# A change to a kernel

A Trainium2 kernel in Tile. Each change is traced through the code before it is run; then its result is given, and at the end why.

## The inputs

From the reference program:

~~~python
kernel_name = 'mk_seq_preln_d1_jaxref_r4_aba6a8'
~~~

The reference program's inputs, by name, type and shape:

~~~text
L0_attn_x: float32 [8, 1024, 256]
L0_attn_gamma: float32 [256]
L0_attn_Wq: float32 [256, 1024]
L0_attn_Wkv: float32 [256, 2048]
L0_attn_W_bilinear: float32 [16, 64, 64]
L0_attn_Wo: float32 [1024, 256]
L0_ffn_ln1_g: float32 [256]
L0_ffn_ln1_b: float32 [256]
L0_ffn_w1: float32 [1024, 256]
L0_ffn_b1: float32 [1024]
L0_ffn_ln2_g: float32 [1024]
L0_ffn_ln2_b: float32 [1024]
L0_ffn_w2: float32 [256, 1024]
L0_ffn_b2: float32 [256]
~~~

## The kernel

This version passes the check below. Lines that stand in the diff are not repeated here, as marked.

~~~python
# ... lines 1 to 4 stand in the diff
from concourse import mybir
from concourse.masks import make_identity
from concourse._compat import with_exitstack
F32 = mybir.dt.float32
F16 = mybir.dt.float16
BF16 = mybir.dt.bfloat16
AF = mybir.ActivationFunctionType
ALU = mybir.AluOpType
AX = mybir.AxisListType
ET = mybir.EngineType
PSUM = bass.MemoryType.PSUM
DRAM = bass.MemoryType.DRAM
P = 128
EPS = 1e-5
# ... lines 19 to 47 stand in the diff
    nc = tc.nc
    NB, S, D = x.shape
    INNER = Wq.shape[1]
    HID = w1.shape[0]
    NT = S // P
    NK = D // P
    NP = INNER // P
# ... lines 55 to 102 stand in the diff
    nc.vector.tensor_scalar(gq, gcol, SW / 8.0, None, ALU.mult)
    gk = const.tile([P, NK], F32, name="gk")
    nc.vector.tensor_scalar(gk, gcol, SW, None, ALU.mult)
    wqkv = const.tile([P, 2, NK, 3 * INNER], F16, name="wqkv")
    def load_w(src, c0, dst0, g):
        for k in range(NK):
            t = big("wld")
            nc.sync.dma_start(t, src[k * P:(k + 1) * P, c0:c0 + 1024])
            hi = wqkv[:, 0, k, dst0:dst0 + 1024]
            nc.scalar.activation(hi, t, AF.Copy, scale=g[:, k:k + 1])
            nc.vector.scalar_tensor_tensor(wqkv[:, 1, k, dst0:dst0 + 1024], t, g[:, k:k + 1], hi, ALU.mult, ALU.subtract)
    load_w(Wkv, 0, INNER, gk)
    load_w(Wq, 0, 0, gq)
    load_w(Wkv, INNER, 2 * INNER, gk)
    cosS = const.tile([P, S], F32, name="cosS")
    nc.sync.dma_start(cosS, cos_t)
    sinS = const.tile([P, S], F32, name="sinS")
    nc.sync.dma_start(sinS, sin_t)
    wb = const.tile([P, 2, NP, P], F16, name="wb")
    tb = big("tb").rearrange("p (a e) -> p a e", a=NP)
    nc.gpsimd.memset(tb, 0.0)
    for h in range(2):
        nc.sync.dma_start(tb[64 * h:64 * h + 64, :, 64 * h:64 * h + 64],
                          Wb[h::2].rearrange("a d e -> d a e"))
    nc.scalar.activation(wb[:, 0], tb, AF.Copy, scale=SB)
    nc.vector.scalar_tensor_tensor(wb[:, 1], tb, SB, wb[:, 0], ALU.mult, ALU.subtract)
    QH = [const.tile([P, 2, S], F16, name=f"QH{i}") for i in range(2)]
    QL = [const.tile([65, 2, S], F16, name=f"QL{i}") for i in range(2)]
    KH = [const.tile([P, 2, S], F16, name=f"KH{i}") for i in range(2)]
    KL = [const.tile([65, 2, S], F16, name=f"KL{i}") for i in range(2)]
    V = [const.tile([P, NT, 2, 129], F16, name=f"V{i}") for i in range(2)]
# ... lines 134 to 187 stand in the diff
                for h in range(2):
                    r = slice(64 * h, 64 * h + 64)
# ... lines 190 to 292 stand in the diff
        t = big("wold").rearrange("p (a d) -> p a d", d=D)
        nc.sync.dma_start(t, Wo[half * 512:half * 512 + 512].rearrange("(a p) d -> p a d", p=P))
        hi = wo[:, 0, half * 4:half * 4 + 4]
        nc.scalar.activation(hi, t, AF.Copy, scale=SW)
        nc.vector.scalar_tensor_tensor(wo[:, 1, half * 4:half * 4 + 4], t, SW, hi, ALU.mult, ALU.subtract)
    def bcast_row(name, v):
# ... lines 299 to 305 stand in the diff
        for half in range(2):
            t = big("tern")
            nc.sync.dma_start(t, rearr(w, half))
            nc.vector.tensor_reduce(parts[:, half:half + 1], t, AX.X, ALU.add, apply_absolute_value=True)
            halves.append(t)
        tot = mm_bank()
        nc.tensor.matmul(tot[:, 0:2], ones_sq, parts, start=True, stop=True)
        inv = scl[:, 2 * idx:2 * idx + 1]
        sc = scl[:, 2 * idx + 1:2 * idx + 2]
# ... lines 315 to 511 stand in the diff
def _rope_constants(n, d):
    theta = (np.float32(1.0) / np.float32(10000.0) ** (np.arange(0, d, 2, dtype=np.float32) / np.float32(d))).astype(np.float32)
    freqs = np.arange(n, dtype=np.float32)[:, None] * theta[None, :]
    emb = np.concatenate([freqs, freqs], axis=-1).astype(np.float64)
    sign = np.where(np.arange(d) % 2 == 0, -1.0, 1.0)
    cos = np.cos(emb).astype(np.float32).T * np.float32(1.0 / SW)
    sin = (np.sin(emb) * sign[None, :]).astype(np.float32).T
    return np.ascontiguousarray(np.tile(cos, (2, 1))), np.ascontiguousarray(np.tile(sin, (2, 1)))
def kernel(**inputs):
    import concourse.bacc as bacc
    from concourse.bass_utils import run_bass_kernel_spmd
    nc = bacc.Bacc("TRN2", target_bir_lowering=False, num_devices=1)
    arrays, args = {}, []
    for name in _INS:
        a = np.ascontiguousarray(inputs[name])
        arrays[f"in_{name}"] = a
        args.append(nc.dram_tensor(f"in_{name}", a.shape, mybir.dt.from_np(a.dtype), kind="ExternalInput").ap())
    shape = arrays["in_L0_attn_x"].shape
    cos, sin = _rope_constants(shape[1], arrays["in_L0_attn_W_bilinear"].shape[1])
    for name, a in (("in_cos", cos), ("in_sin", sin)):
        arrays[name] = a
        args.append(nc.dram_tensor(name, a.shape, F32, kind="ExternalInput").ap())
    args.append(nc.dram_tensor("out_0", shape, F32, kind="ExternalOutput").ap())
    with tile.TileContext(nc) as tc:
        encoder(tc, *args)
    r = run_bass_kernel_spmd(nc, [arrays], core_ids=[0])
    return r.results[0]["out_0"]
~~~

## The check

Each version is built for the chip and then run in the instruction-level simulator with its race detector on. The run must end, and the outputs must be finite and agree with the reference within bounds. A version can fail by a data race, a semaphore race, a deadlock, NaN or inf, wrong values, a read of memory that it has not written, or a refusal by the build. The simulator fills memory that was never written with NaN and refuses most reads of bytes that still belong to an earlier tile. Tile gives a tile its slot at its first write; tiles of one tag take their slots in the order in which the code first writes them, while other ready work may be reordered; a deadlock over slots is found when the kernel is built.

## Change 1, to the kernel above

~~~diff
--- before.py
+++ after.py
@@ -1,4 +1,5 @@
 from contextlib import ExitStack
+from functools import partial
 import numpy as np
 import concourse.bass as bass
 import concourse.tile as tile
@@ -19,29 +20,32 @@
 MAGIC = 12582912.0
 SW = 64.0
 SB = 16.0
-LAG = 2
-class Work:
-    def __init__(self):
-        self.units = []
-        self.cost = 0.0
-        self.credit = 0.0
-    def add(self, cost, fn, slot=0):
-        self.units.append((cost, fn, slot))
-        self.cost += cost
-    def fill(self, ns, slot):
-        self.credit += ns
-        while self.units and self.units[0][0] * 0.5 <= self.credit and self.units[0][2] <= slot:
-            cost, fn, _ = self.units.pop(0)
-            self.credit -= cost
-            self.cost -= cost
-            fn()
-        if not self.units:
-            self.credit = 0.0
-    def drain(self):
-        while self.units:
-            cost, fn, _ = self.units.pop(0)
-            fn()
-        self.cost = self.credit = 0.0
+ORDER = (("av", 4), ("t", 1), ("lo", 2), ("hi", 0), ("row", 1), ("norm", 4), ("f", 0), ("F", 0), ("low", 2),
+         ("out", 4), ("misc", 0))
+COPY_DVE = (5, 6)
+PLAN = {
+    0: "n.load r.k0",
+    1: "r.k1",
+    2: "n.stats P.f10",
+    3: "r.kA P.f11",
+    4: "p.loads r.kB P.g r.v0",
+    5: "r.kC r.v1",
+    6: "P.gs r.q0",
+    7: "P.us r.q1",
+    8: "P.ul p.wo0",
+    9: "r.qA p.wo1",
+    10: "r.qB p.wo2",
+    11: "r.qC p.st r.b0",
+    12: "n.norm p.z r.b1",
+    13: "p.h P.f20",
+    14: "n.low P.f21",
+    15: "P.f22",
+}
+MANUAL = None
+HP = 100
+PB = 4
+PL = 3
+DVE_SLOTS = (2, 3, 8, 9)
 @with_exitstack
 def encoder(ctx: ExitStack, tc: tile.TileContext, x, gamma, Wq, Wkv, Wb, Wo,
             ln1_g, ln1_b, w1, b1, ln2_g, ln2_b, w2, b2, cos_t, sin_t, out):
@@ -55,48 +59,76 @@
     NH = HID // P
     HW = 512
     const = ctx.enter_context(tc.tile_pool(name="const", bufs=1))
-    work = ctx.enter_context(tc.tile_pool(name="work", bufs=1))
-    psS = ctx.enter_context(tc.tile_pool(name="psS", bufs=2, space=PSUM))
-    psm = ctx.enter_context(tc.tile_pool(name="psm", bufs=1, space=PSUM))
     dram = ctx.enter_context(tc.tile_pool(name="dram", bufs=1, space=DRAM))
-    ctx.enter_context(tc.manual_schedule(engines={ET.PE}))
+    main = ctx.enter_context(ExitStack())
+    work = main.enter_context(tc.tile_pool(name="work", bufs=1))
+    psS = main.enter_context(tc.tile_pool(name="psS", bufs=3, space=PSUM))
+    psm = main.enter_context(tc.tile_pool(name="psm", bufs=1, space=PSUM))
+    if MANUAL:
+        main.enter_context(tc.manual_schedule(engines=MANUAL))
     def mm_bank(dtype=F32):
         if dtype == F32:
-            return psm.tile([P, HW], F32, tag="mm", name="mm", bufs=2)
-        return psm.tile([P, 2 * HW], F16, tag="mm", name="mm16", bufs=2)
+            return psm.tile([P, HW], F32, tag="mm", name="mm", bufs=1)
+        return psm.tile([P, 2 * HW], F16, tag="mm", name="mm16", bufs=1)
     def big(name):
         return work.tile([P, 1024], F32, tag="big", name=name, bufs=3)
+    pav = psm.tile([P, HW], F32, name="pav")
+    av4 = pav[:, 0:260].rearrange("p (j d) -> p j d", d=65)
+    trh = pav[:, 320:384].bitcast(F16)
+    row = pav[0:1, 384:512]
     ident = const.tile([P, P], F16, name="ident")
     make_identity(nc, ident)
-    nhalf = const.tile([P, 1], F32, name="nhalf")
+    nhalf = const.tile([P, 2], F32, name="nhalf")
     nc.gpsimd.memset(nhalf, -0.5)
     ones_sq = const.tile([P, P], F32, name="ones_sq")
     nc.gpsimd.memset(ones_sq, 1.0)
+    def rstd(mv, scale, bias, pool):
+        k = mv.shape[1]
+        r = pool.tile([P, k], F32, tag="r", name="r", bufs=4)
+        rsqrt(r, mv[:, :, 1], scale, bias)
+        nm = pool.tile([P, k], F32, tag="nm", name="nm", bufs=4)
+        nc.gpsimd.tensor_tensor(nm, mv[:, :, 0], r, ALU.mult)
+        nc.gpsimd.tensor_scalar(nm, nm, -1.0, None, ALU.mult)
+        return r, nm
     def rsqrt(dst, src, scale, bias):
         nc.gpsimd.tensor_scalar(dst, src, scale, bias, ALU.mult, ALU.add)
-        nc.gpsimd.tensor_tensor(dst, dst, nhalf, ALU.pow)
+        nc.gpsimd.tensor_tensor(dst, dst, nhalf[:, 0:dst.shape[1]], ALU.pow)
     xnT_of = {}
     def xnT(b):
         if b not in xnT_of:
             xnT_of[b] = work.tile([P, 2 * NK, S], F16, tag="xnT", name="xnT", bufs=2)
         return xnT_of[b]
     def pre(b, t):
-        xt = work.tile([P, D], F32, tag="xt", name="xt", bufs=2)
-        nc.sync.dma_start(xt, x[b, t * P:(t + 1) * P, :])
-        st = work.tile([P, 6], F32, tag="st", name="st", bufs=2)
-        nc.vector.bn_stats(st, xt)
-        mv = work.tile([P, 2], F32, tag="mv", name="mv", bufs=2)
-        nc.vector.bn_aggr(mv, st)
-        r = work.tile([P, 1], F32, tag="r", name="r", bufs=2)
-        rsqrt(r, mv[:, 1:2], 1.0 + EPS, EPS * EPS)
-        z = work.tile([P, D], F32, tag="z", name="z", bufs=2)
-        nc.vector.tensor_scalar(z, xt, mv[:, 0:1], r, ALU.subtract, ALU.mult)
-        zs = work.tile([P, 2, D], F16, tag="zs", name="zs", bufs=2)
-        nc.scalar.copy(zs[:, 0, :], z)
-        nc.vector.tensor_tensor(zs[:, 1, :], z, zs[:, 0, :], ALU.subtract)
-        nc.sync.dma_start_transpose(xnT(b)[:, :, t * P:(t + 1) * P], zs.rearrange("p a d -> p (a d)"))
-    for t in range(NT):
-        pre(0, t)
+        d = {}
+        def load():
+            d["x"] = work.tile([P, 2, D], F32, tag="xt", name="xt", bufs=1)
+            nc.sync.dma_start(d["x"], x[b, t * P:(t + 2) * P, :].rearrange("(a p) d -> p a d", p=P))
+        def stats():
+            st = work.tile([P, 2, 6], F32, tag="st", name="st", bufs=2)
+            mv = d["mv"] = work.tile([P, 2, 2], F32, tag="mv", name="mv", bufs=2)
+            for a in range(2):
+                nc.vector.bn_stats(st[:, a, :], d["x"][:, a, :])
+            for a in range(2):
+                nc.vector.bn_aggr(mv[:, a, :], st[:, a, :])
+            d["r"], d["nm"] = rstd(mv, 1.0 + EPS, EPS * EPS, work)
+        def norm():
+            z = d["x"]
+            for a in range(2):
+                nc.scalar.activation(z[:, a, :], z[:, a, :], AF.Identity, bias=d["nm"][:, a:a + 1],
+                                     scale=d["r"][:, a:a + 1])
+            zs = d["zs"] = work.tile([P, 2, 2, D], F16, tag="zs", name="zs", bufs=1)
+            nc.scalar.copy(zs[:, :, 0, :], z)
+        def low():
+            zs = d["zs"]
+            nc.vector.tensor_tensor(zs[:, :, 1, :], d["x"], zs[:, :, 0, :], ALU.subtract)
+            for a in range(2):
+                nc.sync.dma_start_transpose(xnT(b)[:, :, (t + a) * P:(t + a + 1) * P],
+                                            zs[:, a].rearrange("p a d -> p (a d)"))
+        return dict(load=load, stats=stats, norm=norm, low=low)
+    for t in range(0, NT, 2):
+        u = pre(0, t)
+        for k in ("load", "stats", "norm", "low"):
+            u[k]()
     gcol = const.tile([P, NK], F32, name="gcol")
     nc.sync.dma_start(gcol, gamma.rearrange("(k p) -> p k", p=P))
     gq = const.tile([P, NK], F32, name="gq")
@@ -134,54 +166,64 @@
     for i in range(2):
         nc.gpsimd.memset(KL[i][64:65], -1.0)
         nc.gpsimd.memset(V[i][:, :, :, 64:65], 1.0)
-    def prep(W, b, hp, i):
+    def prep(b, hp, i):
         xT = xnT_of[b]
         tmp = {}
-        def proj(kind, half):
+        def proj(kind, half, part):
             c0 = (0 if kind == "q" else INNER) + hp * P
             cols = slice(half * HW, half * HW + HW)
+            if part == 0:
+                tmp["mm"] = mm_bank()
+            mm = tmp["mm"]
+            ops = [(wi, xi, k) for wi, xi in ((0, 0), (1, 0), (0, 1)) for k in range(NK)]
+            for n in ((0, 1), (2, 3, 4, 5))[part]:
+                wi, xi, k = ops[n]
+                nc.tensor.matmul(mm, wqkv[:, wi, k, c0:c0 + P], xT[:, xi * NK + k, cols],
+                                 start=n == 0, stop=n == len(ops) - 1)
+            if part == 0:
+                return
             if half == 0:
-                tmp[kind, "s"] = work.tile([P, S], F32, tag="qs", name="qs", bufs=1)
-                tmp[kind, "t"] = work.tile([P, S], F32, tag="qt", name="qt", bufs=1)
-            mm = mm_bank()
-            n = 0
-            for k in range(NK):
-                for wi, xi in ((0, 0), (1, 0), (0, 1)):
-                    nc.tensor.matmul(mm, wqkv[:, wi, k, c0:c0 + P], xT[:, xi * NK + k, cols],
-                                     start=n == 0, stop=n == 3 * NK - 1)
-                    n += 1
-            nc.scalar.activation(tmp[kind, "s"][:, cols], mm, AF.Copy, scale=1.0 / SW)
-            nc.vector.tensor_tensor(tmp[kind, "t"][:, cols], mm, cosS[:, cols], ALU.mult)
+                tmp["s"] = work.tile([P, S], F32, tag="qs", name="qs", bufs=1)
+                tmp["t"] = work.tile([P, S], F32, tag="qt", name="qt", bufs=1)
+            nc.scalar.activation(tmp["s"][:, cols], mm, AF.Copy, scale=1.0 / SW)
+            nc.vector.tensor_tensor(tmp["t"][:, cols], mm, cosS[:, cols], ALU.mult)
             if half == 1:
-                rope(kind)
-        def rope(kind):
-            s, t = tmp[kind, "s"], tmp[kind, "t"]
-            sw = work.tile([P, S], F32, tag="qw", name="qw", bufs=1)
-            sv = s.rearrange("(a two) n -> a two n", two=2)
-            wv = sw.rearrange("(a two) n -> a two n", two=2)
-            nc.sync.dma_start(wv[:, 0, :], sv[:, 1, :])
-            nc.sync.dma_start(wv[:, 1, :], sv[:, 0, :])
-            nc.gpsimd.tensor_tensor(sw, sw, sinS, ALU.mult)
-            nc.vector.tensor_tensor(t, t, sw, ALU.add)
-            hi = work.tile([P, S], F16, tag="rhi", name="rhi", bufs=2)
-            nc.scalar.copy(hi, t)
-            lo = work.tile([P, S], F16, tag="rlo", name="rlo", bufs=2)
-            nc.vector.tensor_tensor(lo, t, hi, ALU.subtract)
-            tmp[kind, "hi"], tmp[kind, "lo"] = hi, lo
+                sw = tmp["w"] = work.tile([P, S], F32, tag="qw", name="qw", bufs=1)
+                sv = tmp["s"].rearrange("(a two) n -> a two n", two=2)
+                wv = sw.rearrange("(a two) n -> a two n", two=2)
+                nc.sync.dma_start(wv[:, 0, :], sv[:, 1, :])
+                nc.sync.dma_start(wv[:, 1, :], sv[:, 0, :])
+        def rope_a(kind):
+            nc.gpsimd.tensor_tensor(tmp["w"], tmp["w"], sinS, ALU.mult)
+        def rope_b(kind):
+            t = tmp["t"]
+            nc.vector.tensor_tensor(t, t, tmp["w"], ALU.add)
+            tmp[kind, "hi"] = work.tile([P, S], F16, tag="rhi", name="rhi", bufs=2)
+            nc.scalar.copy(tmp[kind, "hi"], t)
+        def rope_c(kind):
+            hi = tmp[kind, "hi"]
+            lo = tmp[kind, "lo"] = work.tile([P, S], F16, tag="rlo", name="rlo", bufs=2)
+            nc.vector.tensor_tensor(lo, tmp["t"], hi, ALU.subtract)
             if kind == "q":
                 for h in range(2):
                     r = slice(64 * h, 64 * h + 64)
                     nc.sync.dma_start(QH[i][0:64, h, :], hi[r])
                     nc.sync.dma_start(QH[i][64:128, h, :], lo[r])
                     nc.sync.dma_start(QL[i][0:64, h, :], hi[r])
-        def bil(half):
+        def bil(half, part):
             cols = slice(half * HW, half * HW + HW)
+            if part == 0:
+                tmp["mm"] = mm_bank()
+            mm = tmp["mm"]
+            ops = ((0, "hi"), (1, "hi"), (0, "lo"))
+            for n in ((0,), (1, 2))[part]:
+                nc.tensor.matmul(mm, wb[:, ops[n][0], hp, :], tmp["k", ops[n][1]][:, cols],
+                                 start=n == 0, stop=n == 2)
+            if part == 0:
+                return
             if half == 0:
                 tmp["kh"] = work.tile([P, S], F16, tag="kth", name="kth", bufs=1)
                 tmp["kl"] = work.tile([P, S], F16, tag="ktl", name="ktl", bufs=1)
-            mm = mm_bank()
-            for n, (wi, src) in enumerate(((0, "hi"), (1, "hi"), (0, "lo"))):
-                nc.tensor.matmul(mm, wb[:, wi, hp, :], tmp["k", src][:, cols], start=n == 0, stop=n == 2)
             nc.scalar.activation(tmp["kh"][:, cols], mm, AF.Copy, scale=1.0 / SB)
             nc.vector.scalar_tensor_tensor(tmp["kl"][:, cols], mm, 1.0 / SB, tmp["kh"][:, cols], ALU.mult, ALU.subtract)
             if half == 1:
@@ -190,103 +232,114 @@
                     nc.sync.dma_start(KH[i][0:64, h, :], tmp["kh"][r])
                     nc.sync.dma_start(KH[i][64:128, h, :], tmp["kh"][r])
                     nc.sync.dma_start(KL[i][0:64, h, :], tmp["kl"][r])
-        def vproj(half):
+        def vproj(half, part):
             c0 = 2 * INNER + hp * P
-            mm = mm_bank().rearrange("p (t c) -> p t c", c=P)
-            for tt in range(4):
+            if part == 0:
+                tmp["mm"] = mm_bank().rearrange("p (t c) -> p t c", c=P)
+            mm = tmp["mm"]
+            ops = [(wi, xi, k) for wi, xi in ((0, 0), (1, 0), (0, 1)) for k in range(NK)]
+            for tt in ((0, 1), (2, 3))[part]:
                 t = half * 4 + tt
-                n = 0
-                for k in range(NK):
-                    for wi, xi in ((0, 0), (1, 0), (0, 1)):
-                        nc.tensor.matmul(mm[:, tt, :], xT[:, xi * NK + k, t * P:(t + 1) * P],
-                                         wqkv[:, wi, k, c0:c0 + P], start=n == 0, stop=n == 3 * NK - 1)
-                        n += 1
+                for n, (wi, xi, k) in enumerate(ops):
+                    nc.tensor.matmul(mm[:, tt, :], xT[:, xi * NK + k, t * P:(t + 1) * P],
+                                     wqkv[:, wi, k, c0:c0 + P], start=n == 0, stop=n == len(ops) - 1)
+            if part == 0:
+                return
             src = mm.rearrange("p t (h d) -> p t h d", h=2)
             dh = V[i][:, half * 4:half * 4 + 4, :, 0:64]
             dl = V[i][:, half * 4:half * 4 + 4, :, 65:129]
             for h in range(2):
                 nc.scalar.activation(dh[:, :, h], src[:, :, h], AF.Copy, scale=1.0 / SW)
                 nc.vector.scalar_tensor_tensor(dl[:, :, h], src[:, :, h], 1.0 / SW, dh[:, :, h], ALU.mult, ALU.subtract)
-        return dict(
-            k0=lambda: proj("k", 0), k1=lambda: proj("k", 1),
-            q0=lambda: proj("q", 0), q1=lambda: proj("q", 1),
-            v0=lambda: vproj(0), v1=lambda: vproj(1),
-            b0=lambda: bil(0), b1=lambda: bil(1))
+        fill = {}
+        for half in range(2):
+            fill[f"k{half}"] = partial(proj, "k", half)
+            fill[f"q{half}"] = partial(proj, "q", half)
+            fill[f"v{half}"] = partial(vproj, half)
+            fill[f"b{half}"] = partial(bil, half)
+        return fill, dict(
+            kA=partial(rope_a, "k"), kB=partial(rope_b, "k"), kC=partial(rope_c, "k"),
+            qA=partial(rope_a, "q"), qB=partial(rope_b, "q"), qC=partial(rope_c, "q"))
     osc = [dram.tile([S, 2, INNER], F16, name=f"osc{i}") for i in range(2)]
     state = {}
-    chunk_no = [0]
-    def a_hi(c):
-        d = dict(c)
+    def a_hi(d):
         i, h, cols = d["i"], d["h"], d["cols"]
         s = psS.tile([P, NT, P], F32, tag="S", name="S")
         for kt in range(NT):
             nc.tensor.matmul(s[:, kt, :], KH[i][:, h, kt * P:(kt + 1) * P], QH[i][:, h, cols],
                              start=kt % 4 == 0, stop=False, skip_group_check=True)
         lm = work.tile([P, P], F16, tag="lm", name="lm", bufs=2)
-        nc.vector.tensor_reduce(lm, s.rearrange("p k q -> p q k"), AX.X, ALU.max)
+        with tc.high_priority(HP):
+            nc.vector.tensor_reduce(lm, s.rearrange("p k q -> p q k"), AX.X, ALU.max)
         d["s"], d["lm"] = s, lm
-        return d
     def a_t(d):
-        tr = psm.tile([P, HW], F32, tag="tr", name="tr", bufs=1)
-        trh = tr[:, 0:64].bitcast(F16)
         nc.tensor.transpose(trh, d["lm"], ident)
         m = work.tile([P, 1], F16, tag="m", name="m", bufs=2)
-        nc.vector.tensor_reduce(m, trh, AX.X, ALU.max)
-        d["tr"], d["m"] = tr, m
+        with tc.high_priority(2 * HP):
+            nc.vector.tensor_reduce(m, trh, AX.X, ALU.max)
+        d["m"] = m
     def a_row(d):
-        row = d["tr"][0:1, 128:256]
-        nc.tensor.matmul(row, d["m"], ident, start=True, stop=True)
-        nc.scalar.copy(QL[d["i"]][64:65, d["h"], d["cols"]], row)
+        nc.tensor.matmul(row, d["m"], ident, start=True, stop=True, skip_group_check=True)
+        eng = nc.vector.tensor_copy if d["slot"] in COPY_DVE else nc.scalar.copy
+        eng(QL[d["i"]][64:65, d["h"], d["cols"]], row)
     def a_lo(d):
         i, h, cols, s = d["i"], d["h"], d["cols"], d["s"]
         for kt in range(NT):
             nc.tensor.matmul(s[:, kt, :], KL[i][:, h, kt * P:(kt + 1) * P], QL[i][:, h, cols],
                              start=False, stop=kt % 4 == 3, skip_group_check=True)
-        p = work.tile([P, NT, P], F32, tag="p", name="p", bufs=LAG + 2)
+        d["pl"] = work.tile([P, NT, P], F16, tag="pl", name="pl", bufs=PL)
+        p = d["p"] = work.tile([P, NT, P], F32, tag="p", name="p", bufs=PB)
         nc.scalar.activation(p, s, AF.Exp)
-        ph = p.bitcast(BF16).rearrange("p k (q two) -> p k q two", two=2)[:, :, :, 1]
-        pl = work.tile([P, NT, P], F16, tag="pl", name="pl", bufs=LAG + 1)
-        eng = nc.vector if chunk_no[0] % 4 == 3 else nc.gpsimd
-        chunk_no[0] += 1
-        eng.tensor_tensor(pl, p, ph, ALU.subtract)
-        d["ph"], d["pl"] = ph, pl
-    def a_avh(d):
-        if d["j"] == 0:
-            state["av"] = psm.tile([P, 4, 65], F32, tag="av", name="av", bufs=1)
-        d["av"] = state["av"]
-        av, v = d["av"][:, d["j"], :], V[d["i"]]
+        d["ph"] = p.bitcast(BF16).rearrange("p k (q two) -> p k q two", two=2)[:, :, :, 1]
+        d["dve"] = d["slot"] in DVE_SLOTS
+        if not d["dve"]:
+            nc.gpsimd.tensor_tensor(d["pl"], p, d["ph"], ALU.subtract)
+    def a_low(d):
+        if d["dve"]:
+            nc.vector.tensor_tensor(d["pl"], d["p"], d["ph"], ALU.subtract)
+    def a_av(d):
+        j, h, v, ph, pl = d["j"], d["h"], V[d["i"]], d["ph"], d["pl"]
         for kt in range(NT):
-            nc.tensor.matmul(av, d["ph"][:, kt, :], v[:, kt, d["h"], 0:65],
+            nc.tensor.matmul(av4[:, j, :], ph[:, kt, :], v[:, kt, h, 0:65],
                              start=kt == 0, stop=False, skip_group_check=True)
-            nc.tensor.matmul(av[:, 0:64], d["ph"][:, kt, :], v[:, kt, d["h"], 65:129],
+            nc.tensor.matmul(av4[:, j, 0:64], ph[:, kt, :], v[:, kt, h, 65:129],
                              start=False, stop=False, skip_group_check=True)
-    def a_avl(d):
-        av, v = d["av"][:, d["j"], :], V[d["i"]]
         for kt in range(NT):
-            nc.tensor.matmul(av, d["pl"][:, kt, :], v[:, kt, d["h"], 0:65],
+            nc.tensor.matmul(av4[:, j, :], pl[:, kt, :], v[:, kt, h, 0:65],
                              start=False, stop=kt == NT - 1, skip_group_check=True)
-        if d["j"] == 3:
-            av = d["av"]
-            r = work.tile([P, 4], F32, tag="rr", name="rr", bufs=2)
-            nc.vector.reciprocal(r, av[:, :, 64])
-            o = work.tile([P, 2, P], F32, tag="o", name="o", bufs=1)
-            nc.vector.tensor_tensor(o.rearrange("p a (h d) -> p (a h) d", h=2), av[:, :, 0:64],
-                                    r[:, :, None].to_broadcast([P, 4, 64]), ALU.mult)
-            q1 = d["qt"] + 1
-            if d["qt"] == 1:
-                state["os"] = work.tile([P, NT, 2, P], F16, tag="os", name="os", bufs=2)
-            os_ = state["os"]
-            nc.scalar.copy(os_[:, q1 - 2:q1, 0, :], o)
-            nc.vector.tensor_tensor(os_[:, q1 - 2:q1, 1, :], o, os_[:, q1 - 2:q1, 0, :], ALU.subtract)
-            if q1 == NT:
-                b, hp = d["b"], d["hp"]
-                for a in range(2):
-                    nc.sync.dma_start(
-                        osc[b % 2].rearrange("(t p) a c -> p t a c", p=P)[:, :, a, hp * P:(hp + 1) * P],
-                        os_[:, :, a, :])
+    def a_norm(d):
+        if d["j"] < 3:
+            return
+        ac = work.tile([P, 4, 65], F32, tag="ac", name="ac", bufs=1)
+        nc.scalar.copy(ac, av4)
+        d["ac"] = ac
+    def a_out(d):
+        if d["j"] < 3:
+            return
+        ac = d["ac"]
+        r = work.tile([P, 4], F32, tag="rr", name="rr", bufs=2)
+        nc.vector.reciprocal(r, ac[:, :, 64])
+        o = work.tile([P, 2, P], F32, tag="o", name="o", bufs=1)
+        nc.vector.tensor_tensor(o.rearrange("p a (h d) -> p (a h) d", h=2), ac[:, :, 0:64],
+                                r[:, :, None].to_broadcast([P, 4, 64]), ALU.mult)
+        q1 = d["qt"] + 1
+        if d["qt"] == 1:
+            state["os"] = work.tile([P, NT, 2, P], F16, tag="os", name="os", bufs=2)
+        os_ = state["os"]
+        nc.scalar.copy(os_[:, q1 - 2:q1, 0, :], o)
+        nc.vector.tensor_tensor(os_[:, q1 - 2:q1, 1, :], o, os_[:, q1 - 2:q1, 0, :], ALU.subtract)
+        if q1 == NT:
+            b, hp = d["b"], d["hp"]
+            for a in range(2):
+                nc.sync.dma_start(
+                    osc[b % 2].rearrange("(t p) a c -> p t a c", p=P)[:, :, a, hp * P:(hp + 1) * P],
+                    os_[:, :, a, :])
     wo = const.tile([P, 2, NP, D], F16, name="wo")
     w1T = const.tile([P, NK, HID], F16, name="w1T")
-    w2T = const.tile([P, NH, D], F16, name="w2T")
+    w2T = const.tile([P, 2, NH, D], F16, name="w2T")
+    b1r = const.tile([2, HID], F16, name="b1r")
+    ones2 = const.tile([2, P], F16, name="ones2")
+    nc.gpsimd.memset(ones2, 1.0)
     scl = const.tile([P, 4], F32, name="scl")
     bc = {}
     def load_wo(half):
@@ -299,7 +352,7 @@
         n = v.shape[0]
         bc[name] = const.tile([P, n], F32, name=name)
         nc.sync.dma_start(bc[name], v.partition_broadcast(P))
-    def ternary(w, idx, rearr):
+    def ternary(w, idx, rearr, half_type=True):
         n_el = w.shape[0] * w.shape[1]
         halves = []
         parts = work.tile([P, 2], F32, tag="tsum", name="tsum", bufs=1)
@@ -315,197 +368,224 @@
         nc.vector.tensor_reduce(inv, tot[:, 0:2], AX.X, ALU.add)
         nc.vector.tensor_scalar(inv, inv, 1.0 / n_el, 1e-5, ALU.mult, ALU.max)
         nc.vector.reciprocal(sc, inv)
-        res = []
         for t in halves:
             nc.vector.tensor_scalar(t, t, sc, MAGIC, ALU.mult, ALU.add)
             nc.vector.tensor_scalar(t, t, MAGIC, 1.0, ALU.subtract, ALU.min)
             nc.vector.tensor_scalar(t, t, -1.0, None, ALU.max)
-            t16 = work.tile([P, 1024], F16, tag="kth", name="t16", bufs=1)
-            nc.scalar.copy(t16, t)
-            res.append((t, t16))
+            t16 = None
+            if half_type:
+                t16 = work.tile([P, 1024], F16, tag="kth", name="t16", bufs=1)
+                nc.scalar.copy(t16, t)
             yield t, t16
+    def scratch(name):
+        return work.tile([P, HID], F32, tag="p", name=name, bufs=PB)
+    def row_of(cols, half, mm):
+        idf = work.tile([P, P], F32, tag="z", name="idf", bufs=2)
+        nc.vector.tensor_scalar(idf, ident, cols[:, half:half + 1], None, ALU.mult)
+        nc.tensor.matmul(mm[:, half * P:(half + 1) * P], ones_sq, idf, start=True, stop=True)
     def load_ffn():
         load_wo(0)
         load_wo(1)
-        bcast_row("b1", b1)
-        bcast_row("g2", ln2_g)
         bcast_row("g1", ln1_g)
         bcast_row("be1", ln1_b)
         bcast_row("e", b2)
+        bc["c"] = const.tile([P, D], F32, name="c")
         for half, (t, t16) in enumerate(ternary(
                 w1, 0, lambda w, half: w[half * 512:half * 512 + 512].rearrange("(a p) d -> p a d", p=P))):
             for a in range(4):
                 nc.sync.dma_start_transpose(
                     w1T[:, :, (half * 4 + a) * P:(half * 4 + a + 1) * P], t16[:, a * D:(a + 1) * D])
-        be2 = big("be2")
+        bf = scratch("bf")
+        nc.sync.dma_start(bf[0:1, :], b1[None, :])
+        nc.vector.tensor_scalar(bf[0:1, :], bf[0:1, :], scl[0:1, 1:2], None, ALU.mult)
+        nc.scalar.copy(b1r[0:1, :], bf[0:1, :])
+        blo = work.tile([P, HID], F16, tag="kth", name="blo", bufs=1)
+        nc.vector.tensor_tensor(blo[0:1, :], bf[0:1, :], b1r[0:1, :], ALU.subtract)
+        nc.sync.dma_start(b1r[1:2, :], blo[0:1, :])
+        be2 = scratch("be2")
         nc.sync.dma_start(be2, ln2_b.partition_broadcast(P))
+        g2 = scratch("g2")
+        nc.sync.dma_start(g2, ln2_g.partition_broadcast(P))
         ec = work.tile([P, 2], F32, tag="ec", name="ec", bufs=1)
-        for half, (t, t16) in enumerate(ternary(w2, 1, lambda w, half: w[half * P:half * P + P])):
-            nc.sync.dma_start_transpose(w2T[:, :, half * P:(half + 1) * P], t16)
-            nc.vector.tensor_tensor(t, t, be2, ALU.mult)
-            nc.vector.tensor_reduce(ec[:, half:half + 1], t, AX.X, ALU.add)
-        idf = work.tile([P, P], F32, tag="z", name="idf", bufs=2)
+        cc = work.tile([P, 2], F32, tag="cc", name="cc", bufs=1)
+        for half, (t, _) in enumerate(ternary(w2, 1, lambda w, half: w[half * P:half * P + P], False)):
+            tb = scratch("tb")
+            nc.vector.tensor_tensor(tb, t, be2, ALU.mult)
+            nc.vector.tensor_reduce(ec[:, half:half + 1], tb, AX.X, ALU.add)
+            nc.vector.tensor_tensor(t, t, g2, ALU.mult)
+            nc.vector.tensor_reduce(cc[:, half:half + 1], t, AX.X, ALU.add)
+            hi = work.tile([P, HID], F16, tag="kth", name="w2h", bufs=1)
+            nc.scalar.copy(hi, t)
+            nc.sync.dma_start_transpose(w2T[:, 0, :, half * P:(half + 1) * P], hi)
+            lo = work.tile([P, HID], F16, tag="ktl", name="w2l", bufs=1)
+            nc.vector.tensor_tensor(lo, t, hi, ALU.subtract)
+            nc.sync.dma_start_transpose(w2T[:, 1, :, half * P:(half + 1) * P], lo)
         mm = mm_bank()
         for half in range(2):
-            nc.vector.tensor_scalar(idf, ident, ec[:, half:half + 1], None, ALU.mult)
-            nc.tensor.matmul(mm[:, half * P:(half + 1) * P], ones_sq, idf, start=True, stop=True)
+            row_of(ec, half, mm)
         nc.vector.scalar_tensor_tensor(bc["e"], mm[:, 0:D], scl[:, 2:3], bc["e"], ALU.mult, ALU.add)
-    def post(b, t):
+        mm = mm_bank()
+        for half in range(2):
+            row_of(cc, half, mm)
+        nc.vector.tensor_copy(bc["c"], mm[:, 0:D])
+    def post(b, t, pool, mm_bank, nb):
         rows = slice(t * P, (t + 1) * P)
         d = {}
         def loads():
-            d["x"] = work.tile([P, D], F32, tag="xr", name="xr", bufs=3)
+            d["x"] = pool.tile([P, D], F32, tag="xr", name="xr", bufs=nb["xr"])
             nc.sync.dma_start(d["x"], x[b, rows, :])
-            d["oT"] = work.tile([P, 2 * NP, P], F16, tag="oT", name="oT", bufs=1)
+            d["oT"] = pool.tile([P, 2 * NP, P], F16, tag="oT", name="oT", bufs=nb["oT"])
             nc.sync.dma_start_transpose(d["oT"], osc[b % 2][rows].rearrange("p a c -> p (a c)"))
-        def s_wo():
-            mm = mm_bank()[:, 0:D]
-            n = 0
-            for a in range(NP):
-                for oi, wi in ((0, 0), (0, 1), (1, 0)):
-                    nc.tensor.matmul(mm, d["oT"][:, oi * NP + a, :], wo[:, wi, a, :],
-                                     start=n == 0, stop=n == 3 * NP - 1)
-                    n += 1
+        def s_wo(third, part):
+            if third == 0 and part == 0:
+                d["mm"] = mm_bank()[:, 0:D]
+            mm = d["mm"]
+            ops = [(oi * NP + a, wi, a) for a in range(NP) for oi, wi in ((0, 0), (0, 1), (1, 0))]
+            lo = third * 8 + part * 4
+            for n in range(lo, lo + 4):
+                oi, wi, a = ops[n]
+                nc.tensor.matmul(mm, d["oT"][:, oi, :], wo[:, wi, a, :], start=n == 0, stop=n == len(ops) - 1)
+            if third == 2 and part == 1:
+                x1 = d["x"]
+                nc.vector.scalar_tensor_tensor(x1, mm, 1.0 / SW, x1, ALU.mult, ALU.add)
+        def s_stats():
             x1 = d["x"]
-            nc.vector.scalar_tensor_tensor(x1, mm, 1.0 / SW, x1, ALU.mult, ALU.add)
-            st = work.tile([P, 6], F32, tag="st", name="st", bufs=2)
+            st = pool.tile([P, 6], F32, tag="st", name="st", bufs=2)
             nc.vector.bn_stats(st, x1)
-            mv = work.tile([P, 2], F32, tag="mv", name="mv", bufs=2)
-            nc.vector.bn_aggr(mv, st)
-            r = work.tile([P, 1], F32, tag="r", name="r", bufs=2)
-            rsqrt(r, mv[:, 1:2], 1.0 + EPS, EPS * EPS)
-            z = work.tile([P, D], F32, tag="z", name="z", bufs=2)
-            nc.vector.tensor_scalar(z, x1, mv[:, 0:1], r, ALU.subtract, ALU.mult)
+            mv = pool.tile([P, 1, 2], F32, tag="mv", name="mv", bufs=2)
+            nc.vector.bn_aggr(mv[:, 0, :], st)
+            d["r"], d["nm"] = rstd(mv, 1.0 + EPS, EPS * EPS, pool)
+        def s_z():
+            z = d["z"] = pool.tile([P, D], F32, tag="z", name="z", bufs=2)
+            nc.scalar.activation(z, d["x"], AF.Identity, bias=d["nm"], scale=d["r"])
             nc.gpsimd.tensor_tensor(z, z, bc["g1"], ALU.mult)
             nc.gpsimd.tensor_tensor(z, z, bc["be1"], ALU.add)
-            zs = work.tile([P, 2, D], F16, tag="zs", name="zs", bufs=2)
+        def s_h():
+            z = d["z"]
+            zs = pool.tile([P, 2, D], F16, tag="hs", name="hs", bufs=1)
             nc.scalar.copy(zs[:, 0, :], z)
             nc.vector.tensor_tensor(zs[:, 1, :], z, zs[:, 0, :], ALU.subtract)
-            d["hT"] = work.tile([P, 2 * NK, P], F16, tag="hT", name="hT", bufs=1)
+            d["hT"] = pool.tile([P, 2 * NK, P], F16, tag="hT", name="hT", bufs=nb["hT"])
             nc.sync.dma_start_transpose(d["hT"], zs.rearrange("p a d -> p (a d)"))
-        def s_f1(half):
-            if half == 0:
-                d["g"] = big("g")
+        def s_f1(half, part):
             cols = slice(half * HW, half * HW + HW)
-            mm = mm_bank()
-            n = 0
-            for k in range(NK):
-                for hl in range(2):
-                    nc.tensor.matmul(mm, d["hT"][:, hl * NK + k, :], w1T[:, k, cols],
-                                     start=n == 0, stop=n == 2 * NK - 1)
-                    n += 1
-            nc.vector.scalar_tensor_tensor(d["g"][:, cols], mm, scl[:, 0:1], bc["b1"][:, cols], ALU.mult, ALU.add)
-            if half == 1:
-                g = d["g"]
-                nc.scalar.activation(g, g, AF.Gelu)
-                st = work.tile([P, 2, 6], F32, tag="st2", name="st2", bufs=1)
-                for q in range(2):
-                    nc.vector.bn_stats(st[:, q, :], g[:, q * HW:(q + 1) * HW])
-                mv = work.tile([P, 2], F32, tag="mv", name="mv", bufs=2)
-                nc.vector.bn_aggr(mv, st)
-                r = work.tile([P, 1], F32, tag="r", name="r", bufs=2)
-                rsqrt(r, mv[:, 1:2], 1.0, EPS)
-                nc.vector.tensor_scalar(g, g, mv[:, 0:1], r, ALU.subtract, ALU.mult)
-                nc.gpsimd.tensor_tensor(g, g, bc["g2"], ALU.mult)
-                us = work.tile([P, 2, HID], F16, tag="big", name="us", bufs=3)
-                nc.scalar.copy(us[:, 0, :], g)
-                nc.vector.tensor_tensor(us[:, 1, :], g, us[:, 0, :], ALU.subtract)
-                d["uT"] = work.tile([P, 2 * NH, P], F16, tag="uT", name="uT", bufs=1)
-                nc.sync.dma_start_transpose(d["uT"], us.rearrange("p a d -> p (a d)"))
-        def s_f2():
-            mm = mm_bank()[:, 0:D]
-            n = 0
-            for k in range(NH):
-                for hl in range(2):
-                    nc.tensor.matmul(mm, d["uT"][:, hl * NH + k, :], w2T[:, k, :],
-                                     start=n == 0, stop=n == 2 * NH - 1)
-                    n += 1
-            y = work.tile([P, D], F32, tag="z", name="y", bufs=2)
-            nc.vector.scalar_tensor_tensor(y, mm, scl[:, 2:3], bc["e"], ALU.mult, ALU.add)
-            nc.gpsimd.tensor_tensor(y, y, d["x"], ALU.add)
-            nc.sync.dma_start(out[b, rows, :], y)
-        return dict(loads=loads, wo=s_wo, f1a=lambda: s_f1(0), f1b=lambda: s_f1(1), f2=s_f2)
-    W = Work()
+            if part == 0:
+                d["mm"] = mm_bank()
+            mm = d["mm"]
+            ops = [(ones2, b1r[:, cols])]
+            ops += [(d["hT"][:, hl * NK + k, :], w1T[:, k, cols]) for k in range(NK) for hl in range(2)]
+            for n in ((0, 1), (2, 3, 4))[part]:
+                nc.tensor.matmul(mm, *ops[n], start=n == 0, stop=n == 4)
+            if part == 1:
+                if half == 0:
+                    d["g"] = pool.tile([P, HID], F32, tag="big", name="g", bufs=nb["big"])
+                nc.scalar.activation(d["g"][:, cols], mm, AF.Copy, scale=scl[:, 0:1])
+        def s_g():
+            sm = d["sm"] = pool.tile([P, 2], F32, tag="sm", name="sm", bufs=2)
+            nc.scalar.activation(d["g"], d["g"], AF.Gelu, accum_out=sm[:, 0:1])
+            nc.gpsimd.tensor_tensor(d["x"], d["x"], bc["e"], ALU.add)
+            nc.gpsimd.tensor_scalar(sm[:, 0:1], sm[:, 0:1], -1.0 / HID, None, ALU.mult)
+        def s_gs():
+            sq = pool.tile([P, HID], F32, tag="big", name="sq", bufs=nb["big"])
+            nc.scalar.activation(sq, d["g"], AF.Square, bias=d["sm"][:, 0:1], accum_out=d["sm"][:, 1:2])
+            r = d["r2"] = pool.tile([P, 1], F32, tag="r2", name="r2", bufs=2)
+            rsqrt(r, d["sm"][:, 1:2], 1.0 / HID, EPS)
+            nc.gpsimd.tensor_tensor(r, r, scl[:, 2:3], ALU.mult)
+        def s_us():
+            g = d["g"]
+            us = d["us"] = pool.tile([P, 2, HID], F16, tag="big", name="us", bufs=nb["big"])
+            nc.scalar.copy(us[:, 0, :], g)
+        def s_ul():
+            g, us = d["g"], d["us"]
+            nc.vector.tensor_tensor(us[:, 1, :], g, us[:, 0, :], ALU.subtract)
+            d["uT"] = pool.tile([P, 2 * NH, P], F16, tag="uT", name="uT", bufs=nb["uT"])
+            nc.sync.dma_start_transpose(d["uT"], us.rearrange("p a d -> p (a d)"))
+        def s_f2(third, part):
+            if third == 0 and part == 0:
+                d["mm"] = mm_bank()[:, 0:D]
+            mm = d["mm"]
+            ops = [(ui * NH + k, wi, k) for ui, wi in ((0, 0), (0, 1), (1, 0)) for k in range(NH)]
+            lo = third * 8 + part * 4
+            for n in range(lo, lo + 4):
+                ui, wi, k = ops[n]
+                nc.tensor.matmul(mm, d["uT"][:, ui, :], w2T[:, wi, k, :], start=n == 0, stop=n == len(ops) - 1)
+            if third == 2 and part == 1:
+                y = pool.tile([P, D], F32, tag="z", name="y", bufs=2)
+                nc.vector.scalar_tensor_tensor(y, bc["c"], d["sm"][:, 0:1], mm, ALU.mult, ALU.add)
+                nc.vector.scalar_tensor_tensor(y, y, d["r2"], d["x"], ALU.mult, ALU.add)
+                nc.sync.dma_start(out[b, rows, :], y)
+        fill = {f"wo{i}": partial(s_wo, i) for i in range(3)}
+        fill |= {f"f1{i}": partial(s_f1, i) for i in range(2)}
+        fill |= {f"f2{i}": partial(s_f2, i) for i in range(3)}
+        return fill, dict(loads=loads, st=s_stats, z=s_z, h=s_h, g=s_g, gs=s_gs, us=s_us, ul=s_ul)
     stages = [(b, hp) for b in range(NB) for hp in range(NP)]
-    def chunks():
-        for si, (b, hp) in enumerate(stages):
-            for qt in range(NT):
-                for h in range(2):
-                    yield dict(si=si, i=si % 2, b=b, hp=hp, qt=qt, h=h, j=(qt % 2) * 2 + h,
-                               cols=slice(qt * P, (qt + 1) * P))
-    def plan(si):
-        b, hp = stages[si]
-        pr = po = None
-        if si + 1 < len(stages):
-            nb, nhp = stages[si + 1]
-            pr = prep(W, nb, nhp, (si + 1) % 2)
-        if b > 0:
-            po = post(b - 1, hp)
-        if pr:
-            W.add(1300, pr["k0"])
-            W.add(1300, pr["k1"])
-        if po:
-            W.add(50, po["loads"], LAG + 1)
-        if po:
-            W.add(2600, po["wo"])
-        if pr:
-            W.add(1300, pr["q0"], LAG + 1)
-            W.add(1300, pr["q1"])
-        if po:
-            W.add(870, po["f1a"])
-            W.add(870, po["f1b"])
-        if pr:
-            W.add(1300, pr["v0"])
-            W.add(650, pr["b0"])
-            W.add(650, pr["b1"])
-            W.add(1300, pr["v1"])
-        if b + 1 < NB and 2 <= hp < 6:
-            W.add(10, lambda: pre(b + 1, 2 * (hp - 2)))
-            W.add(10, lambda: pre(b + 1, 2 * (hp - 2) + 1))
-        if po:
-            W.add(1720, po["f2"])
-    pr = prep(W, 0, 0, 0)
-    for u in ("k0", "k1", "q0", "q1", "v0", "v1", "b0", "b1"):
-        pr[u]()
+    per_stage = 2 * NT
+    seq = [dict(i=si % 2, b=b, hp=hp, qt=qt, h=h, j=(qt % 2) * 2 + h, cols=slice(qt * P, (qt + 1) * P))
+           for si, (b, hp) in enumerate(stages) for qt in range(NT) for h in range(2)]
+    n = len(seq)
+    def run_unit(got, name):
+        fill, misc = got
+        if name in fill:
+            fill[name](0)
+            fill[name](1)
+        else:
+            misc[name]()
+    pr = prep(0, 0, 0)
+    for u in ("k0", "k1", "kA", "kB", "kC", "q0", "q1", "qA", "qB", "qC", "v0", "v1", "b0", "b1"):
+        run_unit(pr, u)
     load_ffn()
-    seq = list(chunks())
-    n = len(seq)
+    depth = max(o for _, o in ORDER)
     live = {}
-    budget = 0.0
-    per_stage = 2 * NT
-    for c in range(-1, n + LAG):
-        lead = c + 1
-        if lead < n and lead % per_stage == 0:
-            W.drain()
-            plan(seq[lead]["si"])
-        slot = lead % per_stage
-        left = per_stage - 1 - slot
-        share = W.cost / max(left, 1) if lead < n else 0.0
-        cur = live[c - LAG] if 0 <= c - LAG < n else None
-        if lead < n:
-            live[lead] = a_hi(seq[lead])
-        if cur:
-            a_avh(cur)
-        W.fill(share * 0.6, slot)
-        if lead < n:
-            a_t(live[lead])
-        if cur:
-            a_avl(cur)
-        if lead < n:
-            a_row(live[lead])
-        W.fill(share * 0.4, slot)
-        if lead < n:
-            a_lo(live[lead])
-        if cur:
-            del live[c - LAG]
-    W.drain()
-    last = [post(NB - 1, t) for t in range(NT)]
-    steps = ("loads", "wo", "f1a", "f1b", "f2")
+    fns = {"hi": a_hi, "t": a_t, "row": a_row, "lo": a_lo, "low": a_low, "av": a_av, "norm": a_norm, "out": a_out}
+    units, before = {}, {}
+    def planned(slot):
+        for u in PLAN.get(slot, "").split():
+            kind, name = u.split(".")
+            got = before.get("p") if kind == "P" else units.get(kind)
+            if got:
+                yield got, name
+    for c in range(n + per_stage):
+        slot = c % per_stage
+        if slot == 0:
+            before, units = units, {}
+            si = c // per_stage
+            b, hp = stages[si] if si < len(stages) else (NB, 0)
+            if si + 1 < len(stages):
+                units["r"] = prep(*stages[si + 1], (si + 1) % 2)
+            if 0 < b < NB:
+                units["p"] = post(b - 1, hp, work, mm_bank, dict(xr=2, oT=1, hT=1, uT=1, st2=1, big=3))
+            if b + 1 < NB and hp % 2 == 0:
+                units["n"] = {}, pre(b + 1, hp)
+        for what, off in ORDER:
+            if what in ("f", "F"):
+                for got, name in planned(slot):
+                    if name in got[0]:
+                        got[0][name](int(what == "F"))
+                continue
+            if what == "misc":
+                for got, name in planned(slot):
+                    if name in got[1]:
+                        got[1][name]()
+                continue
+            k = c - off
+            if not 0 <= k < n:
+                continue
+            if what == "hi":
+                live[k] = dict(seq[k], n=k)
+            live[k]["slot"] = slot
+            fns[what](live[k])
+    main.close()
+    tail = ctx.enter_context(tc.tile_pool(name="tail", bufs=2))
+    pst = ctx.enter_context(tc.tile_pool(name="pst", bufs=6, space=PSUM))
+    last = [post(NB - 1, t, tail, lambda: pst.tile([P, HW], F32, tag="mm", name="mm"),
+                 dict(xr=8, oT=3, hT=3, uT=3, st2=2, big=6)) for t in range(NT)]
+    steps = ("loads", "wo0 wo1 wo2 st z h", "f10 f11", "g gs us ul", "f20 f21 f22")
     for k in range(NT + len(steps)):
         for si, s in reversed(list(enumerate(steps))):
             t = k - si
             if 0 <= t < NT:
-                last[t][s]()
+                for u in s.split():
+                    run_unit(last[t], u)
 _INS = ["L0_attn_x", "L0_attn_gamma", "L0_attn_Wq", "L0_attn_Wkv", "L0_attn_W_bilinear", "L0_attn_Wo",
         "L0_ffn_ln1_g", "L0_ffn_ln1_b", "L0_ffn_w1", "L0_ffn_b1", "L0_ffn_ln2_g", "L0_ffn_ln2_b",
         "L0_ffn_w2", "L0_ffn_b2"]
~~~

### Trace

1. The diff, in order.
- Header: `partial`; `Work`/`LAG` become the tables `ORDER`, `PLAN`, `PB`, `PL`, `DVE_SLOTS`; `MANUAL = None`.
- Pools: `psS` 2→3, `mm` 2→1; `tr` and `av` tiles become one bank `pav` with views `av4`, `trh`, `row`; closable stack `main`.
- `rstd`, two-column `nhalf`; `pre` handles two row tiles in four units.
- `prep` units split into parts 0/1 and rope steps.
- Attention: `a_hi`…`a_out`, new `ac`.
- Weights: `b1r`, `ones2`, two-part `w2T`, `bc["c"]`, scratch in tag `p`.
- `post` with pool arguments; new main loop; tail pools `tail` and `pst`.

2. PSUM space. An `S` tile is 8×128×4 = 4096 B, two banks; three make 6. `mm` is 1 and `pav` 1: 8 of 8. After `main.close()`, `pst` takes 6. This fits.

3. Do the views of `pav` overlap? `av4` is columns 0–259, `trh` 320–383 (64 words, 128 F16), `row` 384–511 on partition 0. They are disjoint. The transpose starts on a word boundary with an even unit-step run.

4. Can a start in `pav` destroy an open sum? By the Trainium skill's PSUM page, `first_mm` clears bits over the bank in the written quadrants, and a 2-byte transpose clears them too. In `a_av`, one j runs 8×2 `ph` matmuls and 8 `pl` matmuls without anything else in code between `start=kt == 0` and `stop=kt == NT - 1`. `a_t` and `a_row` come afterward in `ORDER`. With `MANUAL = None` PE order is the scheduler's, but all three use one tile and one bank, where Tile keeps TensorE accesses in queue order and serializes pairs of engines. The next j's start clears only bits; the finished columns of earlier j stay. `a_norm` copies `av4` at j = 3 in the same trip, before the next trip's j = 0.

5. Attention skew by hand. c=0: hi(0). c=1: t(0), hi(1), row(0). c=2: t(1), lo(0), hi(2), row(1), low(0). c=4: av(0), t(3), lo(2), hi(4). lo(k) at k+2 follows row(k) at k+1, so QL row 64 is written first. hi(3) takes S(0)'s slot at c=3, after exp of 0 was issued at c=2. `lm` lives one trip, two buffers. At c, `p` holds c-4 (ending), c-3 and c-2: at most 3 against `PB = 4` and `PL = 3`. `a_low` writes `pl` in the same trip as its `a_lo`, so `slot` and `dve` agree, and the code order of first writes stays k, k+1. In the last trips k stops at n-1; offset 4 ends at c = n+3, inside `n + per_stage`.

6. Could the next stage's preparation overwrite operands still needed? For stage si, `prep` writes parity (si+1)%2, shared with si-1. The last chunk of si-1 does lo in slot 1 and av in slot 3. `r.v0` writes V in slot 4; `qC` writes QH/QL in slot 11, and `b1` writes KH/KL in slot 12. All lie later, and stage si+1's first hi comes at the next slot 0.

7. One `mm` bank: do open groups meet? The fills by slot are k0, k1, f10, f11, v0, v1, q0, q1, wo0, wo1, wo2, b0, b1, f20, f21, f22 for slots 0–15: exactly one each. wo spans 8–10 and f2 spans 13–15 with only misc units beside them. Part 0 and part 1 are adjacent `f` and `F`. No other `mm` allocation falls inside an open group, so there is no slot cycle.

8. Tile lives in `prep`. `qt` of k ends at `kC`, slot 5; `q0` takes it at slot 6. `qw` of k ends at slot 4; q takes it at slot 7. `rhi`/`rlo` hold k until b1 (slot 12) and q from 10/11: two buffers suffice.

9. `post` across stages. For hp=0, `p.loads` in slot 4 reads `osc`; the previous batch's last `a_out` writes it in slot 3, earlier in code, so Tile sees write before read. `xr` lives from slot 4 to slot 15 of the next stage: two live, `xr=2`. `big` serves g, sq and us, and 3 cover them. `oT`, `hT` and `uT` each end before reuse. The extra stage drains the last `P` units with `b = NB` and creates no new post.

10. `pre`: even hp 0, 2, 4, 6 cover t = 0…7; the last `low` is slot 14 of hp=6, before `prep` of the next batch at hp=7 runs. `xt` and `zs` single buffers are reused two stages later.

11. FFN algebra. `b1r` holds b1·(1/inv) as hi+lo; the scale `scl[:, 0:1]` restores inv. `sm0` is -mean; Square with that bias sums (g-mean)²; `r2` = rstd·`scl[:, 2:3]`. y = r2·(mm - mean·c) + x + e, where c sums w2·g2 and e holds b2 plus the ln2 bias term. `d["x"]` gains e in `s_g`, after its LN1 reads. The form matches the removed formula, with hi/lo on both factors of f2.

12. `load_ffn` slots: bf, be2, g2, tb, tb use tag `p`; the second tb reuses bf, already consumed. `idf` in `z` and one `mm` at a time do not cycle. Both rows of `b1r` are written (copy, then DMA) before `s_f1`.

13. Legality. `rstd` runs on gpsimd with SBUF only. `a_row` on VectorE goes PSUM partition 0 to SBUF partition 64, the same move ScalarE makes. The y instruction has one PSUM tensor input, `mm`. Accumulator outputs are fp32, and the Trainium skill's activation page lists them as a sum along the free dimension.

14. SBUF bytes. const: wqkv 24576, cos/sin 8192, wb 4096, Q/K 32768, V 8256, wo 8192, w1T 4096, w2T 8192, b1r 2048, ones2 256, four rows 4096, ones_sq 512, ident 256, five small 160: 105696. work: big 12288, xnT 16384, xt 2048, zs 2048, q* 12288, rhi/rlo 8192, kth/ktl 4096, lm 512, p 16384, pl 6144, ac 1056, o 1024, os 8192, xr 2048, oT 4096, hT 1024, uT 4096, z 2048, hs 1024, small 800: 105792. Total 211488 against about 212992, leaving roughly 1504. It fits, narrowly.

15. Tail. In trip k, f2(k-4) runs before g(k-3), so `sm` and `r2` with two buffers suffice; `big=6` covers g of k-2 plus g, sq and us of k-3; `xr=8` covers all rows. `main` closes after every main unit has been issued, and nothing in the tail names a `work` tile.

16. Weighing. No fault was met. The riskiest new access is the shared `pav` bank without manual PE order; `ORDER` puts each full `a_av` group before `a_t` and `a_row`, and the single tile keeps that order. Residual risks are the narrow SBUF margin and the unprinted behaviour of `tc.high_priority`. The forecast is a pass.

Verdict before the run: it passes the check (chance of passing: 79 in 100).

### Result

The version passed the check.

## Why change 1 passed

A near version was refused by the build:

~~~text
ValueError: I-91: Engine Pool is invalid for TensorScalarPtr instruction. Must be DVE. A scalar_tensor_tensor runs only on the Vector engine (DVE), and the compiler refuses the program. Use nc.vector.scalar_tensor_tensor
  line 615, in kernel: encoder(tc, *args)
  line 130, in encoder: u[k]()
  line 112, in stats: d["r"], d["nm"] = rstd(mv, 1.0 + EPS, EPS * EPS, work)
  line 90, in rstd: nc.gpsimd.scalar_tensor_tensor(nm, mv[:, :, 0], -1.0, r, ALU.mult, ALU.mult)
~~~

From that version to this one:

~~~diff
--- before.py
+++ after.py
@@ -88,5 +88,6 @@
         rsqrt(r, mv[:, :, 1], scale, bias)
         nm = pool.tile([P, k], F32, tag="nm", name="nm", bufs=4)
-        nc.gpsimd.scalar_tensor_tensor(nm, mv[:, :, 0], -1.0, r, ALU.mult, ALU.mult)
+        nc.gpsimd.tensor_tensor(nm, mv[:, :, 0], r, ALU.mult)
+        nc.gpsimd.tensor_scalar(nm, nm, -1.0, None, ALU.mult)
         return r, nm
     def rsqrt(dst, src, scale, bias):
~~~

The place where a near version broke is the new `rstd`, which computes the negated mean times the reciprocal deviation on Pool. Two lines keep it legal: `nc.gpsimd.tensor_tensor(nm, mv[:, :, 0], r, ALU.mult)` and `nc.gpsimd.tensor_scalar(nm, nm, -1.0, None, ALU.mult)`.

The near version fused them as `nc.gpsimd.scalar_tensor_tensor(nm, mv[:, :, 0], -1.0, r, ALU.mult, ALU.mult)`. The build refused it at the first call, from `stats`: "Engine Pool is invalid for TensorScalarPtr instruction. Must be DVE." The deciding rule, that this fused form runs only on the Vector engine, comes from the message.

The arithmetic is the same either way. Both split forms have precedent in `rsqrt`, which uses `nc.gpsimd.tensor_scalar` and `nc.gpsimd.tensor_tensor` in the kernel before the change. The change's other `scalar_tensor_tensor` calls are on `nc.vector`.

Elsewhere the counts close: PSUM is 6 + 1 + 1 = 8 banks, and each slot from 0 to 15 has one fill on the single `mm` bank. The split's behaviour on a chip was not run.

The trace in hindsight. The forecast was right. Step 13 touched the decisive place, but "`rstd` runs on gpsimd with SBUF only" tests memory access alone; whether Pool accepts each instruction form was not asked, and the near version broke exactly there.

Recounted, step 14's 105696 + 105792 = 211488 bytes stands, as do step 7's sixteen fills and step 5's bound of at most three `p` tiles.

Steps 4 and 16 rest partly on a guess: one shared tile gives TensorE queue order, and the scheduler is taken to emit disjoint views of `pav` in code order once `MANUAL = None`. The pass settles that for this build only, along with the doubts over the SBUF margin and `tc.high_priority`.

To carry over. When a change adds or moves an operation to Pool, check that the engine accepts that exact instruction form as well as its operands' memory: here `tensor_tensor` and `tensor_scalar` built, while `scalar_tensor_tensor` was refused.
